# A change to a kernel

A Trainium2 kernel in Tile for eight cores. Each change is traced through the code before it is run; then its result is given, and at the end why.

## The inputs

From the reference program:

~~~python
kernel_name = 'mk_decoder_preln_d1_seqx_r4_1612eb'
~~~

The reference program's inputs, by name, type and shape, before any split over the cores:

~~~text
x: bfloat16 [16, 256, 512]
ctx_2048: bfloat16 [16, 256, 512]
L0_attn_Wq: bfloat16 [512, 512]
L0_attn_bq: bfloat16 [512]
L0_attn_Wk: bfloat16 [512, 512]
L0_attn_bk: bfloat16 [512]
L0_attn_Wv: bfloat16 [512, 512]
L0_attn_bv: bfloat16 [512]
L0_attn_Wo: bfloat16 [512, 512]
L0_attn_bo: bfloat16 [512]
L0_attn_slopes: bfloat16 [16]
L0_xattn_ssm_kernel: bfloat16 [32, 512]
L0_xattn_D: bfloat16 [32]
L0_ffn_router_gate: bfloat16 [8, 512]
L0_ffn_expert_gate_up: bfloat16 [8, 512, 512]
L0_ffn_expert_down: bfloat16 [8, 256, 512]
~~~

## The kernel

This version passes the check below.

~~~python
import numpy as np
import ml_dtypes
import concourse.bass as bass
from concourse import mybir
from concourse.kernels.custom_comms.mesh import tile_mesh_allgather_device
BF = mybir.dt.bfloat16
F32 = mybir.dt.float32
ALU = mybir.AluOpType
ACT = mybir.ActivationFunctionType
GROUPS = [list(range(8))]
EPS = 1e-5
def input_shard_spec():
    c = ("core_a", "core_b", "hbm")
    return {"x": (c, None, None), "ctx_2048": (c, None, None)}
def view(ap, off, dims):
    return bass.AP(ap.tensor, ap.offset + off, [list(ap.ap[0])] + [list(d) for d in dims])
def kernel(tc, ins, outs):
    nc = tc.nc
    out = outs[0]
    X = ins["x"][:, :, :].rearrange("b (h p) e -> p (b h) e", p=128)
    C = ins["ctx_2048"][:, :, :].rearrange("b (h p) e -> p (b h) e", p=128)
    ident_np = np.eye(128, dtype=np.float32)
    j = np.arange(128)[:, None]
    i = np.arange(256)[None, :]
    A_np = np.concatenate([-np.abs(i - j), -np.abs(i - j - 128)], axis=1).astype(np.float32)
    const_np = np.concatenate([ident_np, A_np], axis=1).astype(ml_dtypes.bfloat16)
    const_d = nc.inline_tensor(const_np, name="const_ia")
    sel_np = np.zeros((8, 8, 128), np.float32)
    for e in range(8):
        sel_np[e, e, :] = 1.0
    selr_np = np.zeros((128, 4, 128), np.float32)
    for r in range(4):
        for f in range(4):
            selr_np[32 * r + f, f, :] = 1.0
    selr_d = nc.inline_tensor(selr_np.reshape(128, 512).astype(ml_dtypes.bfloat16), name="const_selr")
    sel_d = nc.inline_tensor(sel_np.reshape(8, 1024).astype(ml_dtypes.bfloat16), name="const_sel")
    kpad_d = nc.dram_tensor("kpad", [32, 640], BF)
    with tc.sbuf_pool(name="one", bufs=1) as one, \
         tc.sbuf_pool(name="s4", bufs=11) as s4, \
         tc.sbuf_pool(name="rot", bufs=2) as rot, \
         tc.sbuf_pool(name="small", bufs=1) as small, \
         tc.tile_pool(name="dr", bufs=1, space=bass.MemoryType.DRAM) as dr, \
         tc.psum_pool(name="pbig", bufs=2) as pbig, \
         tc.psum_pool(name="pacc", bufs=2) as pacc, \
         tc.psum_pool(name="pmm", bufs=2) as pmm:
        def t4(name):
            return s4.tile([128, 2112], BF, name=name, tag="s4k")
        def mmt(dt=F32, name="mm"):
            return pmm.tile([128, 512], F32, name=name, tag="mm") if dt == F32 else pmm.tile([128, 512], BF, name=name, tag="mm")
        xt = one.tile([128, 4, 512], BF, name="xt")
        for b in range(2):
            nc.sync.dma_start(out=xt[:, 2 * b:2 * b + 2, :], in_=X[:, 2 * b:2 * b + 2, :])
        cst = one.tile([128, 640], BF, name="cst")
        nc.scalar.dma_start(out=cst[:], in_=const_d[:, :])
        ident = cst[:, 0:128]
        A = cst[:, 128:640]
        wn = {}
        def load_w(nm, eng):
            t = t4("wn" + nm)
            eng.dma_start(out=t[:, 0:2048].rearrange("p (c e) -> p c e", c=4),
                          in_=ins["L0_attn_W" + nm][:, :].rearrange("(c p) e -> p c e", p=128))
            wn[nm] = t[:, 0:2048].rearrange("p (c e) -> p c e", c=4)
        load_w("q", nc.scalar)
        load_w("k", nc.sync)
        kp = small.tile([32, 640], BF, name="kp")
        dcol = small.tile([32, 1], BF, name="dcol")
        nc.gpsimd.memset(kp[:, 0:128], 0.0)
        nc.sync.dma_start(out=kp[:, 128:640], in_=ins["L0_xattn_ssm_kernel"][:, :])
        nc.sync.dma_start(out=dcol[:], in_=ins["L0_xattn_D"][:].rearrange("(p o) -> p o", o=1))
        brow = small.tile([8, 128], BF, name="brow")
        nc.scalar.dma_start(out=brow[0:4, :], in_=ins["L0_attn_bq"][:].rearrange("(c p) -> c p", p=128))
        nc.scalar.dma_start(out=brow[4:8, :], in_=ins["L0_attn_bk"][:].rearrange("(c p) -> c p", p=128))
        slp = small.tile([128, 16], BF, name="slp")
        nc.scalar.dma_start(out=slp[:], in_=ins["L0_attn_slopes"][:].partition_broadcast(128))
        load_w("v", nc.scalar)
        ct = rot.tile([128, 4, 512], BF, name="ct", tag="ct", bufs=1)
        nc.sync.dma_start(out=ct[:], in_=C)
        bv = small.tile([128, 512], BF, name="bv")
        nc.scalar.dma_start(out=bv[:], in_=ins["L0_attn_bv"][:].partition_broadcast(128))
        bo = small.tile([128, 512], BF, name="bo")
        nc.scalar.dma_start(out=bo[:], in_=ins["L0_attn_bo"][:].partition_broadcast(128))
        rg = small.tile([8, 512], BF, name="rg")
        nc.scalar.dma_start(out=rg[:], in_=ins["L0_ffn_router_gate"][:, :])
        sel = small.tile([8, 8, 128], BF, name="sel")
        nc.scalar.dma_start(out=sel[:], in_=sel_d[:, :].rearrange("k (e m) -> k e m", e=8))
        selr = small.tile([128, 4, 128], BF, name="selr")
        nc.scalar.dma_start(out=selr[:], in_=selr_d[:, :].rearrange("k (e m) -> k e m", e=4))
        nc.vector.tensor_add(out=kp[:, 128:129], in0=kp[:, 128:129], in1=dcol[:])
        nc.sync.dma_start(out=kpad_d[:, :], in_=kp[:])
        load_w("o", nc.scalar)
        mhalf = small.tile([128, 1], F32, name="mhalf")
        nc.vector.memset(mhalf[:], -0.5)
        SI = one.tile([128, 16, 128], BF, name="SI")
        nc.gpsimd.tensor_mul(out=SI[:], in0=view(ident, 0, [[0, 16], [1, 128]]),
                             in1=view(slp[:], 0, [[1, 16], [0, 128]]))
        def layernorm(src, dst, uid):
            st = rot.tile([128, 6], F32, name="st" + uid, tag="st", bufs=4)
            mv = rot.tile([128, 2], F32, name="mv" + uid, tag="mv", bufs=4)
            rs = rot.tile([128, 1], F32, name="rs" + uid, tag="rs", bufs=4)
            nc.vector.bn_stats(out=st[:], in_=src)
            nc.vector.bn_aggr(out=mv[:], in_=st[:])
            nc.vector.tensor_scalar_add(out=mv[:, 1:2], in0=mv[:, 1:2], scalar1=EPS)
            nc.gpsimd.tensor_tensor(out=rs[:], in0=mv[:, 1:2], in1=mhalf[:], op=ALU.pow)
            nc.vector.tensor_scalar(out=dst, in0=src, scalar1=mv[:, 0:1], scalar2=rs[:],
                                    op0=ALU.subtract, op1=ALU.mult)
        cnt = [0]
        def copy(dst, src):
            cnt[0] += 1
            if cnt[0] % 2:
                nc.vector.tensor_copy(out=dst, in_=src)
            else:
                nc.scalar.copy(out=dst, in_=src)
        def transpose4(srcs, name):
            ps = mmt(BF, name)
            for k in range(4):
                nc.tensor.transpose(out=ps[:, k * 128:(k + 1) * 128], in_=srcs[k], identity=ident)
            return ps
        xT = t4("xT")[:, 0:2048].rearrange("p (c t) -> p c t", c=4)
        for t in range(4):
            xh = rot.tile([128, 512], BF, name="xh", tag="ln", bufs=3)
            layernorm(xt[:, t, :], xh[:], f"a{t}")
            ps = transpose4([xh[:, k * 128:(k + 1) * 128] for k in range(4)], "trx")
            copy(xT[:, :, t * 128:(t + 1) * 128], ps[:].rearrange("p (c t) -> p c t", c=4))
        xb = one.tile([128, 4, 512], F32, name="xb")
        for t in range(4):
            nc.gpsimd.tensor_add(out=xb[:, t, :], in0=xt[:, t, :], in1=bo[:])
        def make_wT(nm):
            w = wn[nm]
            wT = t4("wT" + nm)[:, 0:2048].rearrange("p (c t) -> p c t", c=4)
            for eb in range(4):
                ps = transpose4([w[:, fb, eb * 128:(eb + 1) * 128] for fb in range(4)], "trw")
                copy(wT[:, eb, :], ps[:])
            return wT
        psb = pmm.tile([128, 512], BF, name="psb", tag="mm")
        nc.tensor.transpose(out=psb[:, 0:8], in_=brow[:], identity=ident[0:8, 0:8])
        for k in range(4):
            nc.tensor.transpose(out=psb[:, 8 + 8 * k:16 + 8 * k], in_=rg[:, k * 128:(k + 1) * 128], identity=ident[0:8, 0:8])
        bcol = small.tile([128, 8], F32, name="bcol")
        nc.vector.tensor_copy(out=bcol[:], in_=psb[:, 0:8])
        rT = small.tile([128, 4, 8], BF, name="rT")
        nc.vector.tensor_copy(out=rT[:].rearrange("p a b -> p (a b)"), in_=psb[:, 8:40])
        SC = 32.0 ** -0.5
        QT = t4("QT")[:, 0:2048].rearrange("p (c t) -> p c t", c=4)
        KT = t4("KT")[:, 0:2048].rearrange("p (c t) -> p c t", c=4)
        wqT = make_wT("q")
        for fb in range(4):
            ps = pacc.tile([128, 512], F32, name="psq", tag="acc")
            for eb in range(4):
                nc.tensor.matmul(ps[:], lhsT=wqT[:, eb, fb * 128:(fb + 1) * 128], rhs=xT[:, eb, :],
                                 start=(eb == 0), stop=(eb == 3))
            nc.vector.tensor_scalar(out=QT[:, fb, :], in0=ps[:], scalar1=bcol[:, fb:fb + 1], scalar2=SC,
                                    op0=ALU.add, op1=ALU.mult)
        wkT = make_wT("k")
        for fb in range(4):
            ps = pacc.tile([128, 512], F32, name="psk", tag="acc")
            for eb in range(4):
                nc.tensor.matmul(ps[:], lhsT=wkT[:, eb, fb * 128:(fb + 1) * 128], rhs=xT[:, eb, :],
                                 start=(eb == 0), stop=(eb == 3))
            nc.scalar.activation(out=KT[:, fb, :], in_=ps[:], func=ACT.Identity, bias=bcol[:, 4 + fb:5 + fb])
        V = t4("V")[:, 0:2112].rearrange("p (t h d) -> p t h d", t=4, h=16)
        nc.gpsimd.memset(V[:, :, :, 32:33], 1.0)
        wvT = make_wT("v")
        for t in range(4):
            ps = pacc.tile([128, 512], F32, name="psv", tag="acc")
            for eb in range(4):
                nc.tensor.matmul(ps[:], lhsT=xT[:, eb, t * 128:(t + 1) * 128], rhs=wvT[:, eb, :],
                                 start=(eb == 0), stop=(eb == 3))
            nc.vector.tensor_add(out=V[:, t, :, 0:32], in0=ps[:].rearrange("p (h d) -> p h d", h=16),
                                 in1=bv[:].rearrange("p (h d) -> p h d", h=16))
        def to_ext(dst, ps, b, half):
            src = ps[:].rearrange("p (l h i) -> p l h i", l=4, h=16)
            d = dst[:, half * 16:(half + 1) * 16, :, b, :].rearrange("p h l i -> p l h i")
            copy(d[:, :, :, 0:8], src)
            nc.gpsimd.tensor_copy(out=d[:, :, :, 8:12], in_=d[:, :, :, 0:4])
        cx = one.tile([128, 32, 4, 2, 12], BF, name="cx")
        for t in range(4):
            cr = rot.tile([128, 512], BF, name="cr", tag="cr", bufs=2)
            nc.gpsimd.tensor_copy(out=cr[:], in_=view(ct[:, t, :], 511, [[-1, 512]]))
            ps = transpose4([cr[:, (3 - k) * 128:(4 - k) * 128] for k in range(4)], "trc")
            to_ext(cx, ps, t // 2, t % 2)
        Y = one.tile([128, 32, 4, 2, 40], BF, name="Y")
        NCH = 4
        HC = 32 // NCH
        for ch in range(NCH):
            T = rot.tile([128, HC, 512], BF, name="T", tag="T", bufs=2)
            nc.sync.dma_start(out=T[:], in_=bass.AP(kpad_d[:, :].tensor, ch * HC * 640 + 1,
                                                    [[1, 128], [640, HC], [1, 512]]))
            kv = rot.tile([128, HC, 4, 2, 40], BF, name="kv", tag="kv", bufs=2)
            for mb in range(4):
                for b in range(2):
                    cs = cx[:, ch * HC:(ch + 1) * HC, mb, b, :]
                    nc.vector.tensor_mul(
                        out=kv[:, :, mb, b, :].rearrange("p h (d i) -> p h d i", d=5),
                        in0=view(cs, 0, [[96, HC], [0, 5], [1, 8]]),
                        in1=view(cs, 0, [[96, HC], [1, 5], [1, 8]]))
            for hp in range(HC // 2):
                ps = pbig.tile([128, 2, 512], F32, name="psy", tag="big")
                for hh in range(2):
                    h = hp * 2 + hh
                    kvh = kv[:, h].rearrange("p m b c -> p (m b c)")
                    for d in range(4):
                        nc.tensor.matmul(ps[:, hh, d * 80:320], lhsT=T[:, h, d * 128:(d + 1) * 128],
                                         rhs=kvh[:, 0:(4 - d) * 80], start=(d == 0), stop=(d == 3))
                hg = ch * HC + hp * 2
                nc.scalar.copy(out=Y[:, hg:hg + 2].rearrange("p h l b c -> p h (l b c)"), in_=ps[:, :, 0:320])
        Wgu = one.tile([128, 8, 4, 512], BF, name="Wgu")
        Wd = one.tile([128, 8, 2, 512], BF, name="Wd")
        for e in range(8):
            nc.sync.dma_start(out=Wgu[:, e], in_=ins["L0_ffn_expert_gate_up"][e].rearrange("(c p) n -> p c n", p=128))
            nc.sync.dma_start(out=Wd[:, e], in_=ins["L0_ffn_expert_down"][e].rearrange("(c p) n -> p c n", p=128))
        woT = make_wT("o")
        ctxT = t4("ctxT")[:, 0:2048].rearrange("p (c t) -> p c t", c=4)
        qx = one.tile([128, 32, 4, 2, 12], BF, name="qx")
        hsT = t4("hsT")[:, 0:2048].rearrange("p (c t) -> p c t", c=4)
        w8 = small.tile([128, 4, 8], BF, name="w8")
        o = xt
        gat = dr.tile([8, 128, 2048], BF, name="gat")
        def scores(ps, L, R, b, half, hp, last):
            for hh in range(2):
                h = half * 8 + hp * 2 + hh
                nc.tensor.matmul(ps[:, hh].rearrange("p a b -> p (a b)"), lhsT=SI[:, h, :], rhs=A,
                                 start=True, stop=False, skip_group_check=True)
            for blk in range(2):
                for hh in range(2):
                    h = half * 8 + hp * 2 + hh
                    r, fb = (h % 4) * 32, h // 4
                    nc.tensor.matmul(ps[:, hh, blk, :],
                                     lhsT=L[r:r + 32, fb, b * 256 + blk * 128: b * 256 + (blk + 1) * 128],
                                     rhs=R[r:r + 32, fb, b * 256:(b + 1) * 256],
                                     start=False, stop=(last and blk == 1), skip_group_check=True)
        def attention(b):
            for half in range(2):
                mz = rot.tile([128, 2, 128], BF, name="mz", tag="mz", bufs=2)
                nc.gpsimd.memset(mz[:], 0.0)
                for hp in range(4):
                    ps = pbig.tile([128, 2, 2, 256], F32, name="psm", tag="big")
                    scores(ps, QT, KT, b, half, hp, True)
                    h0 = half * 8 + hp * 2
                    nc.vector.tensor_reduce(out=view(mz[:], 32 * (h0 % 4) + h0 // 4, [[32, 2], [128, 2]]),
                                            in_=ps[:], axis=mybir.AxisListType.X, op=ALU.max, negate=True)
                pst = mmt(BF, "trm")
                for ib in range(2):
                    nc.tensor.transpose(out=pst[:, ib * 128:(ib + 1) * 128], in_=mz[:, ib, :], identity=ident)
                mT = rot.tile([128, 256], BF, name="mT", tag="mT", bufs=2)
                nc.vector.tensor_copy(out=mT[:], in_=pst[:, 0:256])
                O = [pacc.tile([128, 512], F32, name=f"O{ib}", tag="acc") for ib in range(2)]
                for hp in range(4):
                    ps = pbig.tile([128, 2, 2, 256], F32, name="pss", tag="big")
                    scores(ps, KT, QT, b, half, hp, False)
                    for hh in range(2):
                        h = half * 8 + hp * 2 + hh
                        r, fb = (h % 4) * 32, h // 4
                        nc.tensor.matmul(ps[:, hh].rearrange("p a b -> p (a b)"), lhsT=selr[r:r + 32, fb, :],
                                         rhs=view(mT[r:r + 32, :], 0, [[0, 2], [1, 256]]),
                                         start=False, stop=True, skip_group_check=True)
                    P = rot.tile([128, 2, 2, 256], BF, name="P", tag="P", bufs=2)
                    nc.scalar.activation(out=P[:], in_=ps[:], func=ACT.Exp)
                    for hh in range(2):
                        h = half * 8 + hp * 2 + hh
                        hl = hp * 2 + hh
                        for ib in range(2):
                            for jb in range(2):
                                nc.tensor.matmul(O[ib][:, hl * 33:(hl + 1) * 33],
                                                 lhsT=P[:, hh, jb, ib * 128:(ib + 1) * 128],
                                                 rhs=V[:, b * 2 + jb, h, :],
                                                 start=(jb == 0), stop=(jb == 1))
                for ib in range(2):
                    t = b * 2 + ib
                    o3 = O[ib][:, 0:264].rearrange("p (h d) -> p h d", h=8)
                    rec = rot.tile([128, 8], F32, name="rec", tag="rec", bufs=4)
                    nc.vector.reciprocal(out=rec[:], in_=o3[:, :, 32])
                    cth = rot.tile([128, 256], BF, name="cth", tag="cth", bufs=3)
                    nc.vector.tensor_mul(out=cth[:].rearrange("p (h d) -> p h d", h=8), in0=o3[:, :, 0:32],
                                         in1=view(rec[:], 0, [[1, 8], [0, 32]]))
                    pst = mmt(BF, "trctx")
                    for k in range(2):
                        nc.tensor.transpose(out=pst[:, k * 128:(k + 1) * 128], in_=cth[:, k * 128:(k + 1) * 128], identity=ident)
                    copy(ctxT[:, half * 2:half * 2 + 2, t * 128:(t + 1) * 128],
                         pst[:, 0:256].rearrange("p (c t) -> p c t", c=2))
        def post_attn(b):
            for ib in range(2):
                t = b * 2 + ib
                ps = pacc.tile([128, 512], F32, name="pso", tag="acc")
                for eb in range(4):
                    nc.tensor.matmul(ps[:], lhsT=ctxT[:, eb, t * 128:(t + 1) * 128], rhs=woT[:, eb, :],
                                     start=(eb == 0), stop=(eb == 3))
                nc.vector.tensor_add(out=xb[:, t, :], in0=ps[:], in1=xb[:, t, :])
                q = rot.tile([128, 512], BF, name="q", tag="ln", bufs=3)
                layernorm(xb[:, t, :], q[:], f"b{t}")
                pst = transpose4([q[:, k * 128:(k + 1) * 128] for k in range(4)], "trq")
                to_ext(qx, pst, b, ib)
        def xattn(b):
            for half in range(2):
                t = b * 2 + half
                PR = [t4(f"PR{n}")[:, 0:2048].rearrange("p (t l h i) -> p t h l i", t=4, l=4, i=8) for n in range(2)]
                Yb = Y[:, half * 16:(half + 1) * 16, :, b, :]
                qb = qx[:, half * 16:(half + 1) * 16, :, b, :]
                for d in range(1, 5):
                    nc.vector.tensor_mul(out=PR[0][:, d - 1], in0=Yb[:, :, :, 8 * d:8 * d + 8], in1=qb[:, :, :, d:d + 8])
                nc.vector.tensor_mul(out=PR[1][:, 0], in0=Yb[:, :, :, 0:8], in1=qb[:, :, :, 0:8])
                for d in range(1, 4):
                    nc.vector.tensor_mul(out=PR[1][:, d, :, :, d:8], in0=Yb[:, :, :, 8 * d:8 * d + 8 - d],
                                         in1=qb[:, :, :, 0:8 - d])
                    nc.vector.tensor_mul(out=PR[1][:, d, :, :, 0:d], in0=Yb[:, :, :, 8 * d + 8 - d:8 * d + 8],
                                         in1=qb[:, :, :, 8 - d:8])
                ps = pacc.tile([128, 512], F32, name="psx", tag="acc")
                for lb in range(4):
                    for k in range(8):
                        lt = PR[k // 4][:, k % 4, :, lb, :].rearrange("p h i -> p (h i)")
                        nc.tensor.matmul(ps[:, lb * 128:(lb + 1) * 128], lhsT=lt, rhs=ident,
                                         start=(k == 0), stop=(k == 7))
                nc.vector.tensor_add(out=xb[:, t, :], in0=ps[:], in1=xb[:, t, :])
                hs = rot.tile([128, 512], BF, name="hs", tag="ln", bufs=3)
                layernorm(xb[:, t, :], hs[:], f"c{t}")
                pst = transpose4([hs[:, k * 128:(k + 1) * 128] for k in range(4)], "trh")
                copy(hsT[:, :, t * 128:(t + 1) * 128], pst[:].rearrange("p (c t) -> p c t", c=4))
                psl = mmt(F32, "psl")
                for fb in range(4):
                    nc.tensor.matmul(psl[:, 0:8], lhsT=hsT[:, fb, t * 128:(t + 1) * 128], rhs=rT[:, fb, :],
                                     start=(fb == 0), stop=(fb == 3))
                lg = rot.tile([128, 8], F32, name="lg", tag="lg", bufs=4)
                nc.vector.tensor_copy(out=lg[:], in_=psl[:, 0:8])
                m8 = rot.tile([128, 8], F32, name="m8", tag="m8", bufs=4)
                nc.vector.max(out=m8[:], in_=lg[:])
                dd = rot.tile([128, 4], F32, name="dd", tag="dd", bufs=4)
                nc.vector.tensor_sub(out=dd[:, 0:1], in0=m8[:, 0:1], in1=m8[:, 1:2])
                nc.scalar.activation(out=dd[:, 1:2], in_=dd[:, 0:1], func=ACT.Tanh, scale=0.5)
                nc.vector.tensor_scalar(out=dd[:, 2:3], in0=dd[:, 1:2], scalar1=-0.5, scalar2=0.5, op0=ALU.mult, op1=ALU.add)
                g1 = rot.tile([128, 8], F32, name="g1", tag="g1", bufs=4)
                g2 = rot.tile([128, 8], F32, name="g2", tag="g2", bufs=4)
                nc.vector.tensor_scalar(out=g1[:], in0=lg[:], scalar1=m8[:, 1:2], scalar2=dd[:, 2:3], op0=ALU.is_ge, op1=ALU.mult)
                nc.vector.tensor_scalar(out=g2[:], in0=lg[:], scalar1=m8[:, 0:1], scalar2=dd[:, 1:2], op0=ALU.is_ge, op1=ALU.mult)
                nc.vector.tensor_add(out=w8[:, t, :], in0=g1[:], in1=g2[:])
        def moe(b):
            psw = mmt(BF, "psw")
            for tt in range(2):
                nc.tensor.transpose(out=psw[0:8, tt * 128:(tt + 1) * 128], in_=w8[:, 2 * b + tt, :], identity=ident)
            wT = rot.tile([8, 256], BF, name="wT8", tag="wT8", bufs=2)
            nc.vector.tensor_copy(out=wT[:], in_=psw[0:8, 0:256])
            wb = t4("wb")[:, 0:2048].rearrange("p (e t) -> p e t", e=8)
            for e2 in range(4):
                ps = mmt(F32, "psb")
                for k in range(2):
                    nc.tensor.matmul(ps[:, k * 256:(k + 1) * 256], lhsT=sel[:, 2 * e2 + k, :], rhs=wT[:], start=True, stop=True)
                nc.scalar.copy(out=wb[:, 2 * e2:2 * e2 + 2, :], in_=ps[:].rearrange("p (e t) -> p e t", e=2))
            acc = [pacc.tile([128, 512], F32, name=f"acc{tt}", tag="acc") for tt in range(2)]
            for e in range(8):
                ps = pbig.tile([128, 2, 2, 256], F32, name="psg", tag="big")
                for gu in range(2):
                    for blk in range(2):
                        for fb in range(4):
                            nc.tensor.matmul(ps[:, gu, blk, :],
                                             lhsT=Wgu[:, e, fb, blk * 256 + gu: blk * 256 + 256: 2],
                                             rhs=hsT[:, fb, b * 256:(b + 1) * 256],
                                             start=(fb == 0), stop=(fb == 3))
                sg = rot.tile([128, 2, 256], BF, name="sg", tag="sg", bufs=2)
                nc.scalar.activation(out=sg[:], in_=ps[:, 0], func=ACT.Silu)
                nc.vector.tensor_mul(out=sg[:], in0=sg[:], in1=view(wb[:, e, :], 0, [[0, 2], [1, 256]]))
                h = rot.tile([128, 2, 256], BF, name="h", tag="h", bufs=2)
                nc.vector.tensor_mul(out=h[:], in0=ps[:, 1], in1=sg[:])
                for tt in range(2):
                    for blk in range(2):
                        nc.tensor.matmul(acc[tt][:], lhsT=h[:, blk, tt * 128:(tt + 1) * 128], rhs=Wd[:, e, blk, :],
                                         start=(e == 0 and blk == 0), stop=(e == 7 and blk == 1))
            for tt in range(2):
                t = 2 * b + tt
                nc.vector.tensor_add(out=o[:, t, :], in0=acc[tt][:], in1=xb[:, t, :])
        attention(0)
        attention(1)
        post_attn(0)
        post_attn(1)
        xattn(0)
        xattn(1)
        moe(0)
        moe(1)
        od = dr.tile([128, 2048], BF, name="od")
        nc.sync.dma_start(out=od[:], in_=o[:].rearrange("p a b -> p (a b)"))
        tile_mesh_allgather_device(tc, gat[:], od[:], replica_groups=GROUPS)
        for r in range(8):
            nc.sync.dma_start(
                out=out[2 * r:2 * r + 2, :, :].rearrange("b (h p) e -> p (b h) e", p=128),
                in_=gat[r].rearrange("p (t e) -> p t e", t=4))
~~~

## The check

Each version is built for the chip and then run in the instruction-level simulator with its race detector on. The run must end, and the outputs must be finite and agree with the reference within bounds. A version can fail by a data race, a semaphore race, a deadlock, NaN or inf, wrong values, a read of memory that it has not written, or a refusal by the build. The simulator fills memory that was never written with NaN and refuses most reads of bytes that still belong to an earlier tile. Tile gives a tile its slot at its first write; tiles of one tag take their slots in the order in which the code first writes them, while other ready work may be reordered; a deadlock over slots is found when the kernel is built.

## Change 1, to the kernel above

~~~diff
--- before.py
+++ after.py
@@ -2,7 +2,7 @@
 import ml_dtypes
 import concourse.bass as bass
 from concourse import mybir
-from concourse.kernels.custom_comms.mesh import tile_mesh_allgather_device
+from concourse.replica_groups import get_cc_xor_peer_info
 BF = mybir.dt.bfloat16
 F32 = mybir.dt.float32
 ALU = mybir.AluOpType
@@ -214,7 +214,7 @@
         hsT = t4("hsT")[:, 0:2048].rearrange("p (c t) -> p c t", c=4)
         w8 = small.tile([128, 4, 8], BF, name="w8")
         o = xt
-        gat = dr.tile([8, 128, 2048], BF, name="gat")
+        gat = dr.tile([2, 8, 128, 1024], BF, name="gat")
         def scores(ps, L, R, b, half, hp, last):
             for hh in range(2):
                 h = half * 8 + hp * 2 + hh
@@ -365,18 +365,32 @@
             for tt in range(2):
                 t = 2 * b + tt
                 nc.vector.tensor_add(out=o[:, t, :], in0=acc[tt][:], in1=xb[:, t, :])
-        attention(0)
-        attention(1)
-        post_attn(0)
-        post_attn(1)
-        xattn(0)
-        xattn(1)
-        moe(0)
-        moe(1)
-        od = dr.tile([128, 2048], BF, name="od")
-        nc.sync.dma_start(out=od[:], in_=o[:].rearrange("p a b -> p (a b)"))
-        tile_mesh_allgather_device(tc, gat[:], od[:], replica_groups=GROUPS)
-        for r in range(8):
-            nc.sync.dma_start(
-                out=out[2 * r:2 * r + 2, :, :].rearrange("b (h p) e -> p (b h) e", p=128),
-                in_=gat[r].rearrange("p (t e) -> p t e", t=4))
+        def send_out(cc, b):
+            for arm in tc.SwitchCoreId([mybir.EngineType.Pool]):
+                r = arm.logical % 8
+                if r == 0:
+                    cc.wait_entry_barrier(synchronizes=[])
+                    n = 0
+                    for k in range(1, 8):
+                        n += bin(get_cc_xor_peer_info(arm.logical + k, k, node_id_4=arm.node_id_4).peer_dma_mask).count("1")
+                    cc.wait_inc(cc.sems[b], n, acquire=[gat[b]])
+                else:
+                    peer = get_cc_xor_peer_info(arm.logical, r, node_id_4=arm.node_id_4)
+                    cc.remote_dma(gat[b, r], o[:, 2 * b:2 * b + 2, :].rearrange("p t e -> p (t e)"),
+                                  remote_sem=cc.sems[b], pid=peer.peer_pid,
+                                  routing_id=peer.peer_routing_id, dma_engine_mask=peer.peer_dma_mask)
+            nc.scalar.dma_start(out=out[b, :, :].rearrange("(h p) e -> p h e", p=128), in_=o[:, 2 * b:2 * b + 2, :])
+            for r in range(1, 8):
+                nc.sync.dma_start(out=out[2 * r + b, :, :].rearrange("(h p) e -> p h e", p=128),
+                                  in_=gat[b, r].rearrange("p (t e) -> p t e", t=2))
+        with tc.collective(replica_groups=GROUPS, shared_outs=[gat[:]], sems=2) as cc:
+            attention(0)
+            post_attn(0)
+            xattn(0)
+            attention(1)
+            post_attn(1)
+            xattn(1)
+            moe(0)
+            send_out(cc, 0)
+            moe(1)
+            send_out(cc, 1)
~~~

### Trace

1. The diff, hunk by hunk.
 - Import: `tile_mesh_allgather_device` goes and `get_cc_xor_peer_info` comes.
 - `gat`: `[8, 128, 2048]` becomes `[2, 8, 128, 1024]` in DRAM pool `dr`, indexed by batch then sender.
 - Tail: `od` and its DMA go. `send_out(cc, b)` adds a Pool switch per core, remote writes into `gat[b, r]`, `cc.sems[b]`, and DMAs to `out` on the scalar and sync queues.
 - Order: `attention(1)` moves after `xattn(0)`, and the whole body sits inside `tc.collective(..., sems=2)`. This touches tags `s4k`, `acc`, `big`, `mm`, `ln` and the tiles `ctxT`, `xb`, `qx`, `hsT`, `w8`, `o`.

2. Size of `gat`. Before: 8*128*2048 = 2,097,152 elements. After: 2*8*128*1024 = 2,097,152. It is equal, and `od` disappears, so DRAM does not grow. No SBUF or PSUM tile is added.

3. Does the new order deadlock tag `s4k`, with 11 slots? First writes in code order: wnq, wnk, wnv, wno, xT, wTq, QT, wTk, KT, V, wTv, which makes 11. `woT` is the 12th and needs a release. `wnq` was last read by the transposes that build `wqT`, which needs nothing later, so a slot comes free. `ctxT` is 13th and can use another of the wn or wT slots.

 In `xattn(0)`, half 0, the first writes are PR0, PR1, then hsT; half 1 writes two PR. Live there, because `attention(1)` is still to come: QT, KT, V, woT, ctxT, which is 5. PR0 and PR1 make 7, hsT makes 8, and the next PR pair makes 10. The remaining old tiles (wn*, wT*, xT) have had their last reads in the projections. `xattn(1)` needs two more pairs, and the earlier pairs end with their `psx` matmuls. Then `wb` for `moe(0)` and for `moe(1)`: QT, KT and V are finished by then. No first write waits for something behind it.

4. PSUM tags. In `attention(1)` each half takes two `acc` tiles, O0 and O1. Before it, `psx` of `xattn(0)` ends at the `tensor_add` into `xb`. Then come `pso`, `psx`, and in `moe(0)` acc0 and acc1, which end at the writes of `o`. `moe(1)` takes two more. Each earlier tile's last reader precedes the next first writer in code, so the two slots rotate without a cycle. `mm` and `big` tiles are consumed just after being filled.

5. Are values used before they are made? `post_attn(0)` reads `ctxT[:, eb, 0:256]`, columns written by `attention(0)`, with both halves filling eb 0..3. `xattn(0)` reads `qx[..., 0, :]`, written by `to_ext(qx, pst, 0, ib)` for ib 0 and 1. `moe(0)` reads `hsT` columns 0..255 and `w8[:, 0:2]`, written by `xattn(0)` at t = 0 and 1. For b = 1 the sets are 256..511 and t = 2, 3. Both batches have their producers ahead.

6. Could the remote read of `o` for b = 0 meet the writes of `moe(1)`? The send reads `o[:, 0:2, :]`, while `moe(1)` writes `o[:, 2, :]` and `o[:, 3, :]`. The byte ranges are disjoint: 0..2047 against 2048..4095 per partition. `o` is `xt`, whose input reads (`layernorm` and the `xb` add) come far earlier and are tracked by tile.

7. Operands of the send. Source `o[:, 2*b:2*b+2, :]` flattens to [128, 1024], contiguous, with partitions on dim 0. Destination `gat[b, r]` is [128, 1024]. Both are bf16, SBUF to DRAM, so no cast occurs and PSUM is not touched.

8. Who sends to whom? For arm.logical = 5, r = 5 and the XOR partner is 5^5 = 0. For 1 it is 0, and for 7 it is 0. All seven senders target core 0, sender r at `gat[b, r]`. On core 0 the count loop asks for sender 0 + k with distance k, k = 1..7, the same pair each sender uses, and adds the set bits of `peer_dma_mask`. That is the engine mask each sender passes. The expected total therefore matches the senders' masks, if each engine increments once. The Trainium skill's DMA page says each participating engine's last descriptor is a strongly ordered +1 that lands after that engine's data, so the full count implies that all seven blocks landed.

9. Can one batch's increments satisfy the other's wait? Batch 0 uses `cc.sems[0]` and batch 1 `cc.sems[1]`; `sems=2` supplies both. The DMA page warns of two transfers in flight sharing one semaphore. Here seven share one, but the wait takes the sum of all seven, so no partial set passes it.

10. Entry barrier. Core 0 calls `cc.wait_entry_barrier(synchronizes=[])` in both `send_out` calls; the senders write no such line. Whether `remote_dma` waits by itself, and whether a second call is accepted, is in lines not printed. No fault can be drawn from them. On core 0, nothing local writes `gat` before the arrivals, so early data overwrites nothing.

11. Output mapping on core 0. `out[b]` comes from local `o[:, 2b:2b+2]`, and `t` is `(b h)`, so batch b, halves 0 and 1. Then `out[2*r + b]` comes from `gat[b, r]`: r = 1, b = 0 gives row 2; r = 4, b = 1 gives row 9; r = 7, b = 1 gives row 15. All 16 rows are written once. `acquire=[gat[b]]` puts the sync reads behind the wait, and the `o` read follows the adds.

12. What do cores 1..7 put in `out`? They run the same DMAs after the switch. Their `gat` receives nothing, so rows 2..15 hold unwritten bytes, and rows 0 and 1 hold the core's own batches. The old all-gather filled every core's `gat`. If the check compares `out` on every core, NaN is certain there. The printed code holds an input spec only; which core's `out` is compared is not printed. The XOR scheme, with core 0 alone receiving, makes sense only if that core's copy is the result.

13. Weighing. Slots, banks, operands, counts and core 0's rows close. The riskiest new access is the read of `gat[b, r]`: on core 0 it is closed by `cc.wait_inc(cc.sems[b], n, acquire=[gat[b]])`; on cores 1..7 nothing closes it, and it matters only if their outputs count or the simulator objects to the copy. The forecast leans to a pass, with NaN on the other cores as the main alternative.

Verdict before the run: it passes the check (chance of passing: 62 in 100).

### Result

The version produced NaN or inf.

~~~text
concourse.bass_interp.WorkerFailure: Worker process crashed during simulation: 6 (exit code 1), 8 (exit code 1)
Worker 6 raised bass_rust.NonfiniteError: gat_674 has 131072 nan elements, 100%
(The other workers' errors are in this exception's `raised`, and on stderr.)
~~~

## Trying a fix

Step 12 found this fault. The message's 131072 NaN elements are 128 * 1024, one whole `gat[b, r]` block, read on workers 6 and 8; how workers are numbered is not printed. Every core needs all eight blocks, as the replaced all-gather gave, because which core's `out` counts is not printed.

~~~diff
--- before.py
+++ after.py
@@ -369,17 +369,14 @@
             for arm in tc.SwitchCoreId([mybir.EngineType.Pool]):
                 r = arm.logical % 8
-                if r == 0:
-                    cc.wait_entry_barrier(synchronizes=[])
-                    n = 0
-                    for k in range(1, 8):
-                        n += bin(get_cc_xor_peer_info(arm.logical + k, k, node_id_4=arm.node_id_4).peer_dma_mask).count("1")
-                    cc.wait_inc(cc.sems[b], n, acquire=[gat[b]])
-                else:
-                    peer = get_cc_xor_peer_info(arm.logical, r, node_id_4=arm.node_id_4)
+                nc.gpsimd.dma_start(out=gat[b, r], in_=o[:, 2 * b:2 * b + 2, :].rearrange("p t e -> p (t e)"))
+                n = 0
+                for k in range(1, 8):
+                    peer = get_cc_xor_peer_info(arm.logical, k, node_id_4=arm.node_id_4)
                     cc.remote_dma(gat[b, r], o[:, 2 * b:2 * b + 2, :].rearrange("p t e -> p (t e)"),
                                   remote_sem=cc.sems[b], pid=peer.peer_pid,
                                   routing_id=peer.peer_routing_id, dma_engine_mask=peer.peer_dma_mask)
-            nc.scalar.dma_start(out=out[b, :, :].rearrange("(h p) e -> p h e", p=128), in_=o[:, 2 * b:2 * b + 2, :])
-            for r in range(1, 8):
+                    n += bin(get_cc_xor_peer_info(arm.logical ^ k, k, node_id_4=arm.node_id_4).peer_dma_mask).count("1")
+                cc.wait_inc(cc.sems[b], n, acquire=[gat[b]])
+            for r in range(8):
                 nc.sync.dma_start(out=out[2 * r + b, :, :].rearrange("(h p) e -> p h e", p=128),
                                   in_=gat[b, r].rearrange("p (t e) -> p t e", t=2))
~~~

Each core now puts its block in its own `gat[b, r]` and in all seven peers' copies, so the eight reads find written bytes and all 16 rows are filled on every core, still one batch at a time. The count sums the masks of the seven senders. New risks are the local Pool DMA inside an arm, the entry barrier now left to `remote_dma`, and the masks of pairs not used before. A pass is likelier than not. Chance of passing: 66 in 100.

The patched version passed the check.

The run confirms that the NaN reads are gone; the patched version was not run on a chip. The patch cures the fault and keeps the per-batch sends, but gives up the single receiver and the direct copy of `o` to `out[b]`. "Every core needs all eight blocks" goes too far: the printed code shows only that no core may read a block it lacks. The printed message names the NaN elements for worker 6 only; that worker 8 met the same read is likely, but its error is not printed. The Pool copy and dropped barrier call were not tested alone, and whether `remote_dma` waits for the entry barrier by itself is in lines not printed.

## Why change 1 failed

The check's own text decides the case: a version fails by "a read of memory that it has not written", and such memory is NaN. What `out` is compared with afterwards does not matter. Nor does the wait help: a count declared in the `r == 0` arm is padded by the join on the other cores, so their reads go ahead without any arrival. Before the change, `tile_mesh_allgather_device` filled `gat` on each core ahead of the same reads.

On a chip cores 1 to 7 of the failing version would copy stale DRAM bytes into their rows 2 to 15. Whether those rows count is not printed.

The trace in hindsight. Step 12 made failure depend on "If the check compares `out` on every core". That condition was not needed: the DMA's source `gat` already meets the check's rule on cores 1 to 7. Its last sentence, that the scheme "makes sense only if that core's copy is the result", is a guess at intent, and it does not excuse the reads on the other cores. Step 13 left open whether "the simulator objects to the copy", which the printed check answers, and so ranked a certain event below a pass.

Step 9's "no partial set passes it" holds for core 0's readers only through `acquire=[gat[b]]`, since `wait_inc` itself executes nothing by default. Steps 3 and 8 hold. The patched version fills each core's `gat`, so its pass does not tell which core's `out` is compared.

To carry over. When an all-gather is replaced by sends that reach only some cores, check for each core whether the reads after the switch touch only bytes that this core received or wrote itself. A DMA that copies never-written bf16 bytes out of DRAM, as of `gat` here, fails this check even if its result is never compared.
